# A change to a kernel

A Trainium2 kernel in Tile for eight cores. Each change is traced through the code before it is run; then its result is given, and at the end why.

## The inputs

From the reference program:

~~~python
kernel_name = 'mk_perceiver_d1_seqx_r2_6412f3'
~~~

The reference program's inputs, by name, type and shape, before any split over the cores:

~~~text
x: bfloat16 [1, 512, 1024]
ctx_512: bfloat16 [1, 8192, 256]
L0_xattn_Wq: bfloat16 [1024, 1024]
L0_xattn_Wkv_expand: bfloat16 [2048, 256]
L0_xattn_Wout: bfloat16 [1024, 1024]
L0_attn_w_gate: bfloat16 [5632, 1024]
L0_attn_norm_gate: bfloat16 [1024]
L0_attn_w_down: bfloat16 [1024, 2816]
L0_attn_norm_down: bfloat16 [2816]
L0_ffn_rms_weight: bfloat16 [1024]
L0_ffn_router_w: bfloat16 [1024, 8]
L0_ffn_w_gate: bfloat16 [8, 1024, 512]
L0_ffn_w_up: bfloat16 [8, 1024, 512]
L0_ffn_w_down: bfloat16 [8, 512, 1024]
L0_ffn_sw_gate: bfloat16 [1024, 512]
L0_ffn_sw_up: bfloat16 [1024, 512]
L0_ffn_sw_down: bfloat16 [512, 1024]
~~~

## The kernel

This version passes the check below.

~~~python
from concourse import mybir
import concourse.bass as bass
from concourse.masks import make_identity
BF = mybir.dt.bfloat16
F32 = mybir.dt.float32
I32 = mybir.dt.int32
ALU = mybir.AluOpType
ACT = mybir.ActivationFunctionType
AX = mybir.AxisListType
G = [list(range(8))]
MAGIC = 12582912.0
ALL = ("core_a", "core_b", "hbm")
CAP = 32
MAN = {mybir.EngineType.PE, mybir.EngineType.DVE, mybir.EngineType.Activation, mybir.EngineType.SP}
def input_shard_spec():
    return {
        "L0_xattn_Wq": (ALL, None),
        "L0_xattn_Wout": (ALL, None),
        "L0_attn_w_down": (None, ALL),
        "L0_attn_norm_down": (ALL,),
    }
def bcast(ap, p):
    return bass.AP(ap.tensor, ap.offset, [[0, p]] + [list(d) for d in ap.ap])
def kernel(tc, ins, outs):
    nc = tc.nc
    pid = nc.partition_id()
    V, A, T, PL = nc.vector, nc.scalar, nc.tensor, nc.gpsimd
    share = {
        "gn": ("gn", 1), "yb": ("gn", 1),
        "probs": ("R", 1), "yr": ("R", 1),
        "woT": ("W", 1), "xa": ("W", 1),
        "pT": ("J", 1),
        "xT": ("A", 1), "qnT": ("A", 1), "wab": ("WAB", 1), "wdab": ("WAB", 1), "swg": ("WAB", 1),
        "xt": ("xt", 1), "swd": ("xt", 1), "wqc": ("wqc", 1), "z2": ("wqc", 1), "wq": ("wq", 1), "zr": ("wq", 1), "junk": ("junk", 1), "x3": ("junk", 1), "er": ("A", 1), "sd": ("J", 1), "eb": ("gn", 1),
        "fe_g": ("eg", 1), "eg": ("eg", 1), "fe_u": ("eu", 1), "eu": ("eu", 1), "fe_d": ("ed", 1), "ed": ("ed", 1),
    }
    with tc.sbuf_pool(name="sb", bufs=1) as sb, tc.psum_pool(name="ps", bufs=1) as ps, tc.manual_schedule(engines=MAN):
        def S(name, shape, dt=BF):
            tag, bufs = share.get(name, (name, 1))
            return sb.tile(shape, dt, name=name, tag=tag, bufs=bufs)
        def SB(name, shape, dt, tag, bufs=2):
            return sb.tile(shape, dt, name=name, tag=tag, bufs=bufs)
        def P(name, shape=None, dt=F32, tag="mm", bufs=5):
            return ps.tile(shape or [128, 512], dt, name=name, tag=tag, bufs=bufs)
        def PT(name, shape):
            return ps.tile(shape, BF, name=name, tag="tp", bufs=2)
        def exch(dst, src, pat, kind, stream=None):
            with tc.collective(replica_groups=G, shared_outs=[dst], sems=1, stream=stream) as cc:
                (r,) = cc.sems
                inc = cc.remote_dma_broadcast_einops(dst, src, remote_sem=r, **{kind: pat})
                cc.wait_inc(r, inc, acquire=[dst])
        def after(inst, dep):
            tc.add_manual_dep(
                inst.ins, dep.ins.name,
                mybir.DependencyInfo(mybir.DependencyClass.Sync, mybir.DependencyReason.DATA),
                reason="hold the load",
            )
        def load(out, in_, dep=None, eng=None):
            i = (eng or nc.sync).dma_start(out=out, in_=in_)
            if dep is not None:
                after(i, dep)
            return i
        lo, hi = slice(0, 64), slice(64, 128)
        halves = (lo, hi)
        zb = S("zb", [128, 512])
        V.memset(zb[:], 0.0)
        def warm(n):
            p = P("warm")
            for _ in range(n):
                T.matmul(p[:], lhsT=zb[:, :128], rhs=zb[:], start=True, stop=True)
        wq = S("wq", [128, 1024])
        load(wq[:], ins["L0_xattn_Wq"][:, :])
        xs = S("xs", [128, 512])
        for h in range(2):
            load(xs[halves[h], :], ins["x"][0][bass.ds(pid * 64, 64), 512 * h : 512 * h + 512], eng=nc.scalar)
        dum = S("dum", [1, 1], F32)
        A.activation(dum[:], zb[:1, :1], ACT.Exp)
        ctx = S("ctx", [128, 4, 256])
        load(ctx[:], ins["ctx_512"][0, 0:512, :].rearrange("(a p) f -> p a f", p=128))
        xt = S("xt", [128, 4, 1024])
        load(xt[:, 3, :], ins["x"][0][384:512, :])
        wkv = S("wkv", [128, 2, 256])
        load(wkv[:, 0, :], ins["L0_xattn_Wkv_expand"][bass.ds(pid * 128, 128), :])
        load(wkv[:, 1, :], ins["L0_xattn_Wkv_expand"][bass.ds(pid * 128 + 1024, 128), :])
        for i in (2, 1, 0):
            load(xt[:, i, :], ins["x"][0][128 * i : 128 * i + 128, :])
        wo = S("wo", [128, 1024])
        load(wo[:], ins["L0_xattn_Wout"][:, :])
        gn = S("gn", [128, 6, 1024])
        wg_in = ins["L0_attn_w_gate"]
        def load_gn(h, part, dep=None):
            r0 = pid * 352 + 2816 * h
            if part == 0:
                load(gn[:, 3 * h : 3 * h + 2, :], wg_in[bass.ds(r0, 256), :].rearrange("(a p) f -> p a f", p=128), dep)
            else:
                load(gn[:96, 3 * h + 2, :], wg_in[bass.ds(r0 + 256, 96), :], dep)
        identf = S("identf", [128, 128], F32)
        make_identity(nc, identf[:])
        ident = S("ident", [128, 128])
        V.tensor_copy(ident[:], identf[:])
        mhalf = S("mhalf", [128, 4], F32)
        PL.memset(mhalf[:], -0.5)
        phalf = S("phalf", [128, 4], F32)
        PL.memset(phalf[:], 0.5)
        def power(name, in_ap, n, e):
            o = S(name, [128, n], F32)
            PL.tensor_tensor(out=o[:], in0=in_ap, in1=e[:, :n], op=ALU.pow)
            return o
        def lnstats(name, src):
            st = S(name + "_st", [128, 12], F32)
            V.bn_stats(st[:, 0:6], src)
            V.tensor_copy(st[lo, 6:12], st[hi, 0:6])
            V.tensor_copy(st[hi, 6:12], st[lo, 0:6])
            mv = S(name + "_mv", [128, 2], F32)
            V.bn_aggr(mv[:], st[:])
            return mv
        def transpose_halves(name, src):
            pt = PT(name + "_p", [128, 4, 2, 64])
            for kk in range(4):
                T.transpose(pt[:, kk].rearrange("p h i -> p (h i)"), src[:, 128 * kk : 128 * kk + 128], ident[:])
            o = S(name, [128, 8, 64])
            V.tensor_copy(o[:].rearrange("p (h kk) i -> p kk h i", h=2), pt[:])
            return o
        zf = S("zf", [128, 128], F32)
        PL.memset(zf[:], 0.0)
        maskf = S("maskf", [128, 128], F32)
        PL.affine_select(out=maskf[:], in_=zf[:], pattern=[[-1, 128]], compare_op=ALU.is_ge, fill=-1e30, base=0, channel_multiplier=1)
        mask = S("mask", [128, 128])
        PL.tensor_copy(mask[:], maskf[:])
        onesf = S("onesf", [128, 128], F32)
        PL.memset(onesf[:], 1.0)
        ones = S("ones", [128, 128])
        PL.memset(ones[:], 1.0)
        trif = S("trif", [64, 64], F32)
        PL.affine_select(out=trif[:], in_=onesf[:64, :64], pattern=[[1, 64]], compare_op=ALU.is_gt, fill=0.0, base=0, channel_multiplier=-1)
        tri = S("tri", [64, 64])
        PL.tensor_copy(tri[:], trif[:])
        iota = S("iota", [128, CAP], F32)
        PL.iota(iota[:], pattern=[[1, CAP]], base=0, channel_multiplier=0, allow_small_or_imprecise_dtypes=True)
        mod16 = S("mod16", [128, 16], F32)
        V.tensor_reduce(out=mod16[:], in_=identf[:].rearrange("q (r p) -> q p r", p=16), axis=AX.X, op=ALU.add)
        sel = S("sel", [128, 4, 64])
        PL.memset(sel[:], 0.0)
        for t in range(4):
            PL.tensor_copy(sel[:, t, t::4], mod16[:])
        rsx = S("rsx", [64, 8, 1], F32)
        rsq = S("rsq", [128, 4, 1], F32)
        def ln1_stats():
            mv1 = lnstats("ln1", xs[:])
            v1 = S("v1", [128, 1], F32)
            V.tensor_scalar(v1[:], mv1[:, 1:2], 1e-5, 64.0, op0=ALU.add, op1=ALU.mult)
            rs1 = power("rs1", v1[:], 1, mhalf)
            exch(rsx[:], rs1[:64], "R p f -> S p R f", "repeat")
        warm(8)
        junk = S("junk", [128, 1024])
        wqm = S("wqm", [128, 1], F32)
        A.activation(junk[:], wq[:], ACT.Copy, scale=1.0 / 1024, accum_out=wqm[:])
        wqc = S("wqc", [128, 1024])
        got_q = V.tensor_scalar(wqc[:], wq[:], wqm[:], None, op0=ALU.subtract)
        def evac2(dst, pt, n):
            i = V.tensor_copy(dst[:, : n // 2], pt[:, : n // 2])
            A.copy(dst[:, n // 2 :], pt[:, n // 2 :])
            return i
        U16 = mybir.dt.uint16
        ctxT = S("ctxT", [128, 2, 512])
        wqT = S("wqT", [128, 8, 128])
        wkvT = S("wkvT", [128, 2, 2, 128])
        xT = S("xT", [128, 4, 8, 128])
        qT = S("qT", [128, 512])
        kT = S("kT", [128, 512])
        vv = S("vv", [128, 4, 128])
        probs = S("probs", [128, 2, 4, 512])
        nmx = S("nmx", [128, 8], F32)
        nmb = S("nmb", [128, 8], F32)
        ssum = S("ssum", [128, 8], F32)
        rsum = S("rsum", [128, 8], F32)
        dia = S("dia", [128, 8, 128])
        pT = S("pT", [128, 2, 4, 512])
        wab = S("wab", [128, 6, 1024])
        po = P("po", tag="acc", bufs=1)
        pabs = P("pabs")
        st = {}
        def tr_ctx():
            pt = PT("ctxT_p", [128, 2, 512])
            for k in range(2):
                for a in range(4):
                    T.transpose(pt[:, k, 128 * a : 128 * a + 128], ctx[:, a, 128 * k : 128 * k + 128], ident[:])
            evac2(ctxT, pt, 2)
        marks = []
        def tr_rows(name, dst, src):
            pt = PT(name, [128, 8, 128])
            for k in range(8):
                T.transpose(pt[:, k, :], src[:, 128 * k : 128 * k + 128], ident[:])
            marks.append(evac2(dst, pt, 8))
        def tr_wkv():
            pt = PT("wkvT_p", [128, 2, 2, 128])
            for k in range(2):
                for j in range(2):
                    T.transpose(pt[:, k, j, :], wkv[:, j, 128 * k : 128 * k + 128], ident[:])
            V.tensor_copy(wkvT[:], pt[:])
        def tr_x(i):
            tr_rows(f"xT_p{i}", xT[:, i], xt[:, i, :])
        def q_proj(i):
            pq = P(f"pq{i}", [128, 128])
            for k in range(8):
                T.matmul(pq[:], lhsT=wqT[:, k, :], rhs=xT[:, i, k, :], start=(k == 0), stop=(k == 7))
            V.tensor_copy(qT[:, 128 * i : 128 * i + 128], pq[:])
        def s_pe(i):
            n = 128 * (i + 1)
            for h in range(2):
                hp = halves[h]
                p_s = P(f"s{h}{i}")
                T.matmul(p_s[:, :n], lhsT=qT[hp, 128 * i : n], rhs=kT[hp, 0:n], start=True, stop=False)
                T.matmul(p_s[:, n - 128 : n], lhsT=ident[:], rhs=mask[:], start=False, stop=True)
                st["s", i, h] = p_s
        def mx(i):
            n = 128 * (i + 1)
            for h in range(2):
                c = 2 * i + h
                V.tensor_reduce(out=nmx[:, c : c + 1], in_=st["s", i, h][:, :n], axis=AX.X, op=ALU.max, negate=True)
            if i == 3:
                V.tensor_copy(rsq[lo], rsx[:, 0::2])
                V.tensor_copy(rsq[hi], rsx[:, 1::2])
            V.tensor_scalar_mul(nmb[:, 2 * i : 2 * i + 2], nmx[:, 2 * i : 2 * i + 2], rsq[:, i, :])
        def ex(i):
            n = 128 * (i + 1)
            for h in range(2):
                c = 2 * i + h
                A.activation(probs[:, h, i, :n], st["s", i, h][:, :n], ACT.Exp, bias=nmb[:, c : c + 1], scale=rsq[:, i, :], accum_out=ssum[:, c : c + 1])
        def rc(i):
            for h in range(2):
                c = 2 * i + h
                V.reciprocal(rsum[:, c : c + 1], ssum[:, c : c + 1])
                V.tensor_scalar(dia[:, c, :], ident[:], rsum[:, c : c + 1], None, op0=ALU.mult)
        def tp_pe(i):
            for h in range(2):
                c = 2 * i + h
                p_t = P(f"pt{h}{i}")
                for j in range(i + 1):
                    T.matmul(p_t[:, 128 * j : 128 * j + 128], lhsT=probs[:, h, i, 128 * j : 128 * j + 128], rhs=dia[:, c, :], start=True, stop=True)
                st["t", i, h] = p_t
        def ev_p(i):
            n = 128 * (i + 1)
            V.tensor_copy(pT[:, 0, i, :n], st["t", i, 0][:, :n])
            A.copy(pT[:, 1, i, :n], st["t", i, 1][:, :n])
        def p_v(i):
            for j in range(i + 1):
                for h in range(2):
                    T.matmul(po[halves[h], 128 * i : 128 * i + 128], lhsT=vv[:, j, 64 * h : 64 * h + 64], rhs=pT[:, h, i, 128 * j : 128 * j + 128], start=(j == 0), stop=(j == i))
        def abs_and(i):
            p = 96 if i % 3 == 2 else 128
            V.tensor_scalar(wab[:p, i, :].bitcast(U16), gn[:p, i, :].bitcast(U16), 0x7FFF, None, op0=ALU.bitwise_and)
        def abs_pe(i):
            p = 96 if i % 3 == 2 else 128
            for c in range(2):
                T.matmul(pabs[:], lhsT=ones[:p, :], rhs=wab[:p, i, 512 * c : 512 * c + 512], start=(i == 0 and c == 0), stop=(i == 5 and c == 1))
        tr_ctx()
        tr_rows("wqT_p", wqT, wqc)
        ln1_stats()
        tr_x(3)
        tr_wkv()
        for h in range(2):
            for part in range(2):
                load_gn(h, part, marks[1])
        q_proj(3)
        pk = P("pk")
        for k in range(2):
            T.matmul(pk[:], lhsT=wkvT[:, k, 0, :], rhs=ctxT[:, k, :], start=(k == 0), stop=(k == 1))
        A.copy(kT[:], pk[:])
        tr_x(2)
        s_pe(3)
        pv = P("pv", [128, 4, 128])
        for a in range(4):
            for k in range(2):
                T.matmul(pv[:, a, :], lhsT=ctxT[:, k, 128 * a : 128 * a + 128], rhs=wkvT[:, k, 1, :], start=(k == 0), stop=(k == 1))
        mx(3)
        ex(3)
        q_proj(2)
        tr_x(1)
        A.copy(vv[:], pv[:])
        s_pe(2)
        q_proj(1)
        mx(2)
        ex(2)
        tr_x(0)
        rc(3)
        tp_pe(3)
        s_pe(1)
        ev_p(3)
        q_proj(0)
        woT_l = S("woT_l", [128, 8, 128])
        tr_rows("woT_p", woT_l, wo)
        woT = S("woT", [128, 8, 8, 128])
        exch(woT[:], woT_l[:], "R p k o -> S p R k o", "repeat")
        mx(1)
        ex(1)
        rc(2)
        tp_pe(2)
        s_pe(0)
        abs_and(0)
        ev_p(2)
        mx(0)
        ex(0)
        p_v(3)
        rc(1)
        abs_and(1)
        tp_pe(1)
        abs_pe(0)
        abs_and(2)
        ev_p(1)
        p_v(2)
        abs_pe(1)
        rc(0)
        abs_and(3)
        tp_pe(0)
        ev_p(0)
        p_v(1)
        abs_pe(2)
        p_v(0)
        abs_and(4)
        at = S("at", [128, 8, 64])
        V.tensor_copy(at[:], po[:].rearrange("p (s t) -> p s t", s=8))
        aT = S("aT", [128, 8, 64])
        exch(aT[:], at[:], "R p S t -> S p R t", "rearrange")
        abs_and(5)
        for i in (3, 4, 5):
            abs_pe(i)
        wst = S("wst", [128, 1], F32)
        A.activation(junk[:, :512], pabs[:], ACT.Copy, accum_out=wst[:])
        wsta = S("wsta", [128, 8], F32)
        exch(wsta[:], wst[:], "R p f -> S p (R f)", "repeat")
        A.activation(dum[:], zb[:1, :1], ACT.Silu)
        def wmean(name, allsum, n):
            s = S(name + "_s", [128, 1], F32)
            V.tensor_reduce(out=s[:], in_=allsum[:], axis=AX.X, op=ALU.add)
            m = S(name + "_m", [128, 3], F32)
            V.tensor_scalar(m[:, 0:1], s[:], 1.0 / n, 1e-5, op0=ALU.mult, op1=ALU.max)
            V.reciprocal(m[:, 1:2], m[:, 0:1])
            V.tensor_scalar_mul(m[:, 2:3], m[:, 0:1], -1.0)
            return m
        def ternary(w, m):
            p = w.shape[0]
            V.tensor_scalar(w, w, m[:p, 2:3], m[:p, 0:1], op0=ALU.max, op1=ALU.min)
            V.tensor_scalar(w, w, m[:p, 1:2], 192.0, op0=ALU.mult, op1=ALU.add)
        wmg = wmean("wmg", wsta, 5632 * 1024)
        for w in (gn[:, 0:2, :], gn[:96, 2, :]):
            ternary(w, wmg)
        warm(4)
        x2 = S("x2", [128, 512], F32)
        py = P("py", tag="acc", bufs=1)
        for k in range(8):
            for h in range(2):
                got_at = T.matmul(py[halves[h], :], lhsT=aT[:, k, :], rhs=woT[:, 4 * h : 4 * h + 4, k, :], start=(k == 0), stop=(k == 7))
        V.tensor_add(x2[:], py[:], xs[:])
        ngb = S("ngb", [128, 512])
        for h in range(2):
            load(ngb[halves[h], :], bcast(ins["L0_attn_norm_gate"][512 * h : 512 * h + 512], 64), got_q)
        wdn = S("wdn", [128, 8, 352])
        load(wdn[:], ins["L0_attn_w_down"].rearrange("(a p) f -> p a f", p=128), got_at)
        ndb = S("ndb", [128, 352])
        load(ndb[:], bcast(ins["L0_attn_norm_down"][:], 128), got_at)
        rwb = S("rwb", [128, 512])
        for h in range(2):
            load(rwb[halves[h], :], bcast(ins["L0_ffn_rms_weight"][512 * h : 512 * h + 512], 64), got_at)
        rtw = S("rtw", [128, 8, 8])
        load(rtw[:], ins["L0_ffn_router_w"].rearrange("(a p) e -> p a e", p=128), got_at)
        eg = S("eg", [128, 8, 512])
        load(eg[:], ins["L0_ffn_w_gate"][bass.ds(pid, 1)].rearrange("o (a p) f -> p (o a) f", p=128), got_at)
        mv2 = lnstats("ln2", x2[:])
        v2 = S("v2", [128, 1], F32)
        PL.tensor_scalar(v2[:], mv2[:, 1:2], 1.0 + 1e-8, 1e-13, op0=ALU.mult, op1=ALU.add)
        sq2 = power("sq2", v2[:], 1, phalf)
        fl2 = S("fl2", [128, 1], F32)
        PL.tensor_scalar(fl2[:], sq2[:], 1e-5, 0.0, op0=ALU.mult, op1=ALU.add)
        c2 = power("c2", v2[:], 1, mhalf)
        z2 = S("z2", [128, 512], F32)
        V.scalar_tensor_tensor(out=z2[:], in0=x2[:], scalar=mv2[:, 0:1], in1=ngb[:], op0=ALU.subtract, op1=ALU.mult)
        am2 = S("am2", [128, 2], F32)
        V.tensor_reduce(out=am2[:, 0:1], in_=z2[:], axis=AX.X, op=ALU.max, apply_absolute_value=True)
        V.tensor_copy(am2[lo, 1:2], am2[hi, 0:1])
        V.tensor_copy(am2[hi, 1:2], am2[lo, 0:1])
        am2m = S("am2m", [128, 1], F32)
        V.tensor_max(am2m[:], am2[:, 0:1], am2[:, 1:2])
        a2 = S("a2", [128, 1], F32)
        V.tensor_scalar(a2[:], am2m[:], fl2[:], 1.0 / 127.0, op0=ALU.max, op1=ALU.mult)
        sc2 = S("sc2", [128, 1], F32)
        V.reciprocal(sc2[:], a2[:])
        zr = S("zr", [128, 512], F32)
        V.tensor_scalar(zr[:], z2[:], sc2[:], MAGIC, op0=ALU.mult, op1=ALU.add)
        qn = S("qn", [128, 512])
        V.tensor_scalar_sub(qn[:], zr[:], MAGIC)
        qnT_l = transpose_halves("qnT_l", qn)
        dq1 = S("dq1", [64, 1], F32)
        V.tensor_mul(dq1[:], a2[:64], c2[:64])
        pdq = P("pdq", [16, 4])
        for t in range(4):
            T.matmul(pdq[:, t : t + 1], lhsT=identf[:64, t:64:4], rhs=dq1[:], start=True, stop=True)
        dq16 = S("dq16", [16, 4], F32)
        V.tensor_copy(dq16[:], pdq[:])
        dqx = S("dqx", [128, 4], F32)
        qnT = S("qnT", [128, 8, 8, 64])
        exch(qnT[:], qnT_l[:], "R p k t -> S p k R t", "repeat")
        exch(dqx[:], dq16[:], "R p t -> S (R p) t", "repeat")
        for w in (gn[:, 3:5, :], gn[:96, 5, :]):
            ternary(w, wmg)
        gT = S("gT", [128, 8, 2, 352])
        def gate_T(k):
            pt = PT(f"gT_p{k}", [128, 2, 352])
            for h in range(2):
                for j in range(3):
                    n = 128 if j < 2 else 96
                    T.transpose(pt[:, h, 128 * j : 128 * j + n], gn[:n, 3 * h + j, 128 * k : 128 * k + 128], ident[:n, :n])
            A.activation(gT[:, k, :, :], pt[:], ACT.Copy, bias=-192.0)
        dqa = S("dqa", [128, 4], F32)
        V.tensor_scalar_mul(dqa[:], dqx[:], wmg[:, 0:1])
        hw = S("hw", [128, 4, 352], F32)
        fst = S("fst", [128, 4, 2], F32)
        fsa = S("fsa", [128, 4, 8, 2], F32)
        s3 = S("s3", [128, 4], F32)
        dq3 = S("dq3", [128, 4], F32)
        hqT = S("hqT", [128, 4, 3, 128])
        hq = S("hq", [128, 4, 352])
        yb = S("yb", [128, 4, 1024])
        yr = S("yr", [128, 4, 1024])
        marks.clear()
        dT = S("dT", [128, 3, 1024])
        def down_T(j):
            n = 128 if j < 2 else 96
            pt = PT(f"dT_p{j}", [128, 1024])
            for a in range(8):
                T.transpose(pt[:n, 128 * a : 128 * a + 128], wdn[:, a, 128 * j : 128 * j + n], ident[:])
            A.activation(dT[:n, j, :], pt[:n, :], ACT.Copy, bias=-192.0)
        def ffn1(t):
            pg = P(f"pg{t}", [128, 352])
            pu = P(f"pu{t}", [128, 352])
            for k in range(8):
                l = qnT[:, k, :, :].rearrange("p r t -> p (r t)")[:, t::4]
                if t == 0:
                    if k == 0:
                        gate_T(0)
                    if k < 7:
                        gate_T(k + 1)
                mm = T.matmul(pg[:], lhsT=l, rhs=gT[:, k, 0, :], start=(k == 0), stop=(k == 7))
                if k == 0:
                    marks.append(mm)
                T.matmul(pu[:], lhsT=l, rhs=gT[:, k, 1, :], start=(k == 0), stop=(k == 7))
            return pg, pu
        def post1(t, pg, pu):
            sg = SB(f"sg{t}", [128, 352], F32, "sg")
            A.activation(sg[:], pg[:], ACT.Silu, scale=dqa[:, t : t + 1])
            hh = SB(f"hh{t}", [128, 352], F32, "hh")
            V.scalar_tensor_tensor(out=hh[:], in0=pu[:], scalar=dqa[:, t : t + 1], in1=sg[:], op0=ALU.mult, op1=ALU.mult)
            jk = SB(f"jk{t}", [128, 352], BF, "jk")
            A.activation(jk[:], hh[:], ACT.Square, accum_out=fst[:, t, 0:1])
            V.tensor_mul(hw[:, t, :], hh[:], ndb[:])
            V.tensor_reduce(out=fst[:, t, 1:2], in_=hw[:, t, :], axis=AX.X, op=ALU.max, apply_absolute_value=True)
        def send_stats(t0, t1):
            exch(fsa[:, t0:t1], fst[:, t0:t1], "R p t f -> S p t R f", "repeat")
        def stats(t0, t1):
            n = t1 - t0
            ssq = S(f"ssq{t0}", [128, n], F32)
            V.tensor_reduce(out=ssq[:], in_=fsa[:, t0:t1, :, 0], axis=AX.X, op=ALU.add)
            v3 = S(f"v3{t0}", [128, n], F32)
            V.tensor_scalar(v3[:], ssq[:], 1.0 / 2816, 1e-8, op0=ALU.mult, op1=ALU.add)
            r3 = power(f"r3{t0}", v3[:], n, mhalf)
            amx = S(f"amx{t0}", [128, n], F32)
            V.tensor_reduce(out=amx[:], in_=fsa[:, t0:t1, :, 1], axis=AX.X, op=ALU.max)
            sq3 = S(f"sq3{t0}", [128, n], F32)
            V.scalar_tensor_tensor(out=sq3[:], in0=v3[:], scalar=1e-5, in1=r3[:], op0=ALU.mult, op1=ALU.mult)
            a3 = S(f"a3{t0}", [128, n], F32)
            V.tensor_max(a3[:], sq3[:], amx[:])
            V.tensor_scalar_mul(a3[:], a3[:], 1.0 / 127.0)
            V.reciprocal(s3[:, t0:t1], a3[:])
            V.scalar_tensor_tensor(out=dq3[:, t0:t1], in0=a3[:], scalar=wmd[:, 0:1], in1=r3[:], op0=ALU.mult, op1=ALU.mult)
        def quant(t):
            hr = SB(f"hr{t}", [128, 352], F32, "hr")
            V.tensor_scalar(hr[:], hw[:, t, :], s3[:, t : t + 1], MAGIC, op0=ALU.mult, op1=ALU.add)
            V.tensor_scalar_sub(hq[:, t, :], hr[:], MAGIC)
        def tr_h(t):
            pt = PT(f"hq_p{t}", [128, 3, 128])
            for j in range(3):
                n = 128 if j < 2 else 96
                T.transpose(pt[:n, j, :], hq[:, t, 128 * j : 128 * j + n], ident[:])
            A.copy(hqT[:, t, 0:2, :], pt[:, 0:2, :])
            V.tensor_copy(hqT[:96, t, 2, :], pt[:96, 2, :])
        def ffn2(t):
            for hf in range(2):
                pd = P(f"pd{t}{hf}")
                for j in range(3):
                    n = 128 if j < 2 else 96
                    T.matmul(pd[:], lhsT=hqT[:n, t, j, :], rhs=dT[:n, j, 512 * hf : 512 * hf + 512], start=(j == 0), stop=(j == 2))
                o = yb[:, t, 512 * hf : 512 * hf + 512]
                if hf == 0:
                    A.mul(o, pd[:], dq3[:, t : t + 1])
                else:
                    V.tensor_scalar_mul(o, pd[:], dq3[:, t : t + 1])
        def send_y(t0, t1):
            exch(yr[:, t0:t1], yb[:, t0:t1], "R (S p) t f -> S (R p) t f", "rearrange")
        wdab = S("wdab", [128, 8, 352])
        V.tensor_scalar(wdab[:].bitcast(U16), wdn[:].bitcast(U16), 0x7FFF, None, op0=ALU.bitwise_and)
        p0 = ffn1(0)
        pdab = P("pdab", [128, 352])
        for a in range(8):
            T.matmul(pdab[:], lhsT=ones[:], rhs=wdab[:, a, :], start=(a == 0), stop=(a == 7))
        wsd = S("wsd", [128, 1], F32)
        A.activation(wdab[:, 0, :], pdab[:], ACT.Copy, accum_out=wsd[:])
        wsda = S("wsda", [128, 8], F32)
        exch(wsda[:], wsd[:], "R p f -> S p (R f)", "repeat")
        post1(0, *p0)
        p1 = ffn1(1)
        post1(1, *p1)
        send_stats(0, 2)
        wmd = wmean("wmd", wsda, 2816 * 1024)
        ternary(wdn[:], wmd)
        p2 = ffn1(2)
        post1(2, *p2)
        down_T(0)
        down_T(1)
        down_T(2)
        send_stats(2, 3)
        p3 = ffn1(3)
        stats(0, 2)
        quant(0)
        quant(1)
        post1(3, *p3)
        send_stats(3, 4)
        tr_h(0)
        tr_h(1)
        ffn2(0)
        stats(2, 3)
        quant(2)
        tr_h(2)
        ffn2(1)
        send_y(0, 2)
        ffn2(2)
        stats(3, 4)
        quant(3)
        tr_h(3)
        ffn2(3)
        send_y(2, 4)
        def halfload(dst, src, a, deps):
            r = src.rearrange("(a p) f -> p a f", p=128)
            n = a // 2
            for i in range(2):
                load(dst[:, n * i : n * i + n, :], r[:, n * i : n * i + n, :], deps[i])
        eu = S("eu", [128, 8, 512])
        euv = ins["L0_ffn_w_up"][bass.ds(pid, 1)].rearrange("o (a p) f -> p (o a) f", p=128)
        edv = ins["L0_ffn_w_down"][bass.ds(pid, 1)].rearrange("o (a p) f -> p (o a) f", p=128)
        load(eu[:], euv, marks[0])
        ed = S("ed", [128, 4, 1024])
        load(ed[:], edv, marks[1])
        swg = S("swg", [128, 8, 512])
        load(swg[:], ins["L0_ffn_sw_gate"].rearrange("(a p) f -> p a f", p=128), marks[2])
        swu = S("swu", [128, 8, 512])
        load(swu[:], ins["L0_ffn_sw_up"].rearrange("(a p) f -> p a f", p=128), marks[3])
        swd = S("swd", [128, 4, 1024])
        load(swd[:], ins["L0_ffn_sw_down"].rearrange("(a p) f -> p a f", p=128), marks[3])
        x3 = S("x3", [128, 512], F32)
        pz = P("pz", tag="acc", bufs=1)
        for t in range(4):
            for h in range(2):
                T.matmul(pz[halves[h], :], lhsT=sel[:, t, :], rhs=yr[:, t, 512 * h : 512 * h + 512], start=(t == 0), stop=(t == 3))
        V.tensor_add(x3[:], pz[:], x2[:])
        warm(6)
        mv3 = lnstats("ln3", x3[:])
        v4 = S("v4", [128, 1], F32)
        PL.tensor_scalar(v4[:], mv3[:, 1:2], 1.0 + 1e-6, 1e-11, op0=ALU.mult, op1=ALU.add)
        c3 = power("c3", v4[:], 1, mhalf)
        z3 = S("z3", [128, 512])
        V.scalar_tensor_tensor(out=z3[:], in0=x3[:], scalar=mv3[:, 0:1], in1=rwb[:], op0=ALU.subtract, op1=ALU.mult)
        hT = transpose_halves("hT", z3)
        hn = S("hn", [128, 512])
        V.tensor_scalar_mul(hn[:], z3[:], c3[:])
        plg = P("plg", [128, 8])
        for k in range(8):
            for h in range(2):
                T.matmul(plg[halves[h], :], lhsT=hT[:, k, :], rhs=rtw[:, k, :], start=(k == 0), stop=(k == 7))
        lg = S("lg", [128, 8], F32)
        V.tensor_scalar_mul(lg[:], plg[:], c3[:])
        l8 = S("l8", [128, 8], F32)
        V.max(l8[:], lg[:])
        mk = S("mk", [128, 8])
        V.tensor_scalar(mk[:], lg[:], l8[:, 1:2], None, op0=ALU.is_ge)
        prk = P("prk", [128, 8])
        for h in range(2):
            T.matmul(prk[halves[h], :], lhsT=tri[:], rhs=mk[:64, :], start=True, stop=True)
        rk = S("rk", [128, 8], F32)
        V.scalar_tensor_tensor(out=rk[:], in0=mk[:], scalar=-1000.0, in1=prk[:], op0=ALU.mult, op1=ALU.add)
        V.tensor_scalar_add(rk[:], rk[:], 1000.0)
        pm_ = S("pmat", [128, 8, CAP])
        V.tensor_tensor(
            out=pm_[:],
            in0=iota[:].unsqueeze(1).to_broadcast([128, 8, CAP]),
            in1=rk[:].unsqueeze(2).to_broadcast([128, 8, CAP]),
            op=ALU.is_equal,
        )
        sd = S("sd", [128, 8, 8, CAP])
        for kp in range(4):
            pdsp = P(f"pdsp{kp}", [128, 2, 8, CAP])
            for kk in range(2):
                k = 2 * kp + kk
                h, c = k // 4, k % 4
                T.matmul(pdsp[:, kk], lhsT=hn[halves[h], 128 * c : 128 * c + 128], rhs=pm_[halves[h], :, :], start=True, stop=True)
            o = sd[:, :, 2 * kp : 2 * kp + 2, :].rearrange("p e k s -> p k e s")
            if kp % 2 == 0:
                V.tensor_copy(o, pdsp[:])
            else:
                A.copy(o, pdsp[:])
        rd = S("rd", [128, 8, 8, CAP])
        exch(rd[:], sd[:], "R p S k s -> S p R k s", "rearrange")
        dl = S("dl", [128, 1], F32)
        V.tensor_sub(dl[:], l8[:, 0:1], l8[:, 1:2])
        th = S("th", [128, 1], F32)
        A.activation(th[:], dl[:], ACT.Tanh, scale=0.5)
        w1 = S("w1", [128, 1], F32)
        V.tensor_scalar(w1[:], th[:], 0.5, 0.5, op0=ALU.mult, op1=ALU.add)
        w2 = S("w2", [128, 1], F32)
        V.tensor_scalar(w2[:], th[:], -0.5, 0.5, op0=ALU.mult, op1=ALU.add)
        wa = S("wa", [128, 8], F32)
        V.tensor_scalar(wa[:], lg[:], l8[:, 0:1], w1[:], op0=ALU.is_equal, op1=ALU.mult)
        wb = S("wb", [128, 8], F32)
        V.tensor_scalar(wb[:], lg[:], l8[:, 1:2], w2[:], op0=ALU.is_equal, op1=ALU.mult)
        V.tensor_add(wa[:], wa[:], wb[:])
        pw = S("pw", [64, 8, CAP])
        V.tensor_tensor(out=pw[:], in0=pm_[:64], in1=wa[:64].unsqueeze(2).to_broadcast([64, 8, CAP]), op=ALU.mult)
        ptw = PT("ptw", [128, 2, 64])
        for a in range(2):
            T.transpose(ptw[:, a, :], pw[:].rearrange("p e s -> p (e s)")[:, a::2], ident[:64, :64])
        pwT = S("pwT", [128, 2, 64])
        V.tensor_copy(pwT[:], ptw[:])
        wov = S("wov", [128, 8], F32)
        V.scalar_tensor_tensor(out=wov[:], in0=rk[:], scalar=CAP - 0.5, in1=wa[:], op0=ALU.is_gt, op1=ALU.mult)
        ovc = S("ovc", [64, 1], F32)
        V.tensor_reduce(out=ovc[:], in_=wov[:64], axis=AX.X, op=ALU.max)
        V.tensor_scalar(ovc[:], ovc[:], 0.0, None, op0=ALU.is_gt)
        pov = P("pov", [1, 1])
        T.matmul(pov[:], lhsT=ovc[:], rhs=onesf[:64, 0:1], start=True, stop=True)
        ovi = S("ovi", [1, 1], I32)
        V.tensor_copy(ovi[:], pov[:])
        def local_gu(name, wg, wu):
            p = P(name)
            for k in range(8):
                T.matmul(p[lo, :], lhsT=hT[:, k, :], rhs=wg[:, k, :], start=(k == 0), stop=(k == 7))
                T.matmul(p[hi, :], lhsT=hT[:, k, :], rhs=wu[:, k, :], start=(k == 0), stop=(k == 7))
            g = SB(name + "g", [64, 512], F32, "lgu_g", 1)
            A.activation(g[:], p[lo, :], ACT.Silu, scale=c3[:64])
            hh = SB(name + "h", [64, 512], BF, "lgu_h", 1)
            V.scalar_tensor_tensor(out=hh[:], in0=p[hi, :], scalar=c3[64:128], in1=g[:], op0=ALU.mult, op1=ALU.mult)
            return hh
        def local_down(name, hh, wd):
            pt = PT(name + "_p", [128, 4, 64])
            for f in range(4):
                T.transpose(pt[:, f, :], hh[:, 128 * f : 128 * f + 128], ident[:64, :64])
            hhT = SB(name + "T", [128, 4, 64], BF, "lgu_T", 1)
            V.tensor_copy(hhT[:], pt[:])
            p = P(name)
            for f in range(4):
                for h in range(2):
                    T.matmul(p[halves[h], :], lhsT=hhT[:, f, :], rhs=wd[:, f, 512 * h : 512 * h + 512], start=(f == 0), stop=(f == 3))
            return p
        shh = local_gu("psh", swg, swu)
        he = S("he", [128, 4, 8 * CAP])
        x4 = S("x4", [128, 512], F32)
        for f in range(4):
            pe_ = P(f"pe{f}", [128, 2, 8 * CAP])
            for k in range(8):
                T.matmul(pe_[:, 0, :], lhsT=eg[:, k, 128 * f : 128 * f + 128], rhs=rd[:, :, k, :], start=(k == 0), stop=(k == 7))
            for k in range(8):
                T.matmul(pe_[:, 1, :], lhsT=eu[:, k, 128 * f : 128 * f + 128], rhs=rd[:, :, k, :], start=(k == 0), stop=(k == 7))
            sg = SB(f"esg{f}", [128, 8 * CAP], BF, "esg")
            A.activation(sg[:], pe_[:, 0, :], ACT.Silu)
            V.tensor_mul(he[:, f, :], pe_[:, 1, :], sg[:])
            if f == 2:
                psd = local_down("psd", shh, swd)
                V.tensor_add(x4[:], psd[:], x3[:])
        eb = S("eb", [128, 2, 2, 512])
        er = S("er", [128, 2, 2, 512])
        for hf in range(2):
            cs = slice(512 * hf, 512 * hf + 512)
            for a in range(2):
                pd = P(f"md{a}{hf}")
                for f in range(4):
                    T.matmul(pd[:], lhsT=he[:, f, a::2], rhs=ed[:, f, cs], start=(f == 0), stop=(f == 3))
                if a == 0:
                    A.copy(eb[:, hf, a, :], pd[:])
                else:
                    V.tensor_copy(eb[:, hf, a, :], pd[:])
            exch(er[:, hf], eb[:, hf], "R (S p) a d -> S (R p) a d", "rearrange")
        n_over = nc.values_load(ovi[:1, :1], min_val=0, max_val=64)
        with tc.If(n_over > 0, name="over"):
            for e in range(8):
                feg = S("fe_g", [128, 8, 512])
                load(feg[:], ins["L0_ffn_w_gate"][e].rearrange("(a p) f -> p a f", p=128))
                feu = S("fe_u", [128, 8, 512])
                load(feu[:], ins["L0_ffn_w_up"][e].rearrange("(a p) f -> p a f", p=128))
                fed = S("fe_d", [128, 4, 1024])
                load(fed[:], ins["L0_ffn_w_down"][e].rearrange("(a p) f -> p a f", p=128))
                fh = local_gu(f"fgu{e}", feg, feu)
                pf = local_down(f"fdn{e}", fh, fed)
                V.scalar_tensor_tensor(out=x4[:], in0=pf[:], scalar=wov[:, e : e + 1], in1=x4[:], op0=ALU.mult, op1=ALU.add)
        pc = P("pc", tag="acc", bufs=1)
        xo = S("xo", [128, 512])
        xa = S("xa", [128, 8, 512])
        for h in range(2):
            for a in range(2):
                T.matmul(pc[halves[h], :], lhsT=pwT[:, a, :], rhs=er[:, h, a, :], start=(a == 0), stop=(a == 1))
            V.tensor_add(xo[halves[h]], pc[halves[h]], x4[halves[h]])
            exch(xa[halves[h]], xo[halves[h]], "R p f -> S p R f", "repeat")
            load(outs[0][0][:, 512 * h : 512 * h + 512].rearrange("(r p) f -> p r f", p=64), xa[halves[h]], eng=nc.sync if h == 0 else nc.scalar)
~~~

## The check

Each version is built for the chip and then run in the instruction-level simulator with its race detector on. The run must end, and the outputs must be finite and agree with the reference within bounds. A version can fail by a data race, a semaphore race, a deadlock, NaN or inf, wrong values, a read of memory that it has not written, or a refusal by the build. The simulator fills memory that was never written with NaN and refuses most reads of bytes that still belong to an earlier tile. Tile gives a tile its slot at its first write; tiles of one tag take their slots in the order in which the code first writes them, while other ready work may be reordered; a deadlock over slots is found when the kernel is built. The race detector takes semaphore waits and drains, with what follows from them, as order. Queue order serves between TensorE's matmuls and transposes, except in the row-tile case below; on another engine it does not order a compute instruction's write after an earlier compute instruction's read, whatever the distance. It also counts as data races, when nothing orders them, two engines on one PSUM bank and 32-partition quadrant, reads included; two matmuls from different row tiles of one tiling mode into one bank and quadrant; and two Pool instructions in which different Q7 cores both read or both write the same 16 partitions, the cores being counted from each operand's start partition. A wait on an engine's compute instruction covers its earlier compute instructions. Most reads of SBUF or PSUM bytes last written under another tensor's name are refused, padding included.

## Change 1, to the kernel above

~~~diff
--- before.py
+++ after.py
@@ -23,7 +23,8 @@
     return bass.AP(ap.tensor, ap.offset, [[0, p]] + [list(d) for d in ap.ap])
 def kernel(tc, ins, outs):
     nc = tc.nc
-    pid = nc.partition_id()
+    pid = nc.sync.partition_id()
+    pid_a = nc.scalar.partition_id()
     V, A, T, PL = nc.vector, nc.scalar, nc.tensor, nc.gpsimd
     share = {
         "gn": ("gn", 1), "yb": ("gn", 1),
@@ -72,7 +73,7 @@
         load(wq[:], ins["L0_xattn_Wq"][:, :])
         xs = S("xs", [128, 512])
         for h in range(2):
-            load(xs[halves[h], :], ins["x"][0][bass.ds(pid * 64, 64), 512 * h : 512 * h + 512], eng=nc.scalar)
+            load(xs[halves[h], :], ins["x"][0][bass.ds(pid_a * 64, 64), 512 * h : 512 * h + 512], eng=nc.scalar)
         dum = S("dum", [1, 1], F32)
         A.activation(dum[:], zb[:1, :1], ACT.Exp)
         ctx = S("ctx", [128, 4, 256])
@@ -151,7 +152,7 @@
             V.tensor_scalar(v1[:], mv1[:, 1:2], 1e-5, 64.0, op0=ALU.add, op1=ALU.mult)
             rs1 = power("rs1", v1[:], 1, mhalf)
             exch(rsx[:], rs1[:64], "R p f -> S p R f", "repeat")
-        warm(8)
+        warm(10)
         junk = S("junk", [128, 1024])
         wqm = S("wqm", [128, 1], F32)
         A.activation(junk[:], wq[:], ACT.Copy, scale=1.0 / 1024, accum_out=wqm[:])
@@ -200,16 +201,20 @@
             V.tensor_copy(wkvT[:], pt[:])
         def tr_x(i):
             tr_rows(f"xT_p{i}", xT[:, i], xt[:, i, :])
-        def q_proj(i):
-            pq = P(f"pq{i}", [128, 128])
+        def q_pe(i):
+            st["q", i] = P(f"pq{i}", [128, 128])
             for k in range(8):
-                T.matmul(pq[:], lhsT=wqT[:, k, :], rhs=xT[:, i, k, :], start=(k == 0), stop=(k == 7))
+                T.matmul(st["q", i][:], lhsT=wqT[:, k, :], rhs=xT[:, i, k, :], start=(k == 0), stop=(k == 7))
+        def q_ev(i):
+            pq = st["q", i]
             V.tensor_copy(qT[:, 128 * i : 128 * i + 128], pq[:])
         def s_pe(i):
             n = 128 * (i + 1)
             for h in range(2):
                 hp = halves[h]
-                p_s = P(f"s{h}{i}")
+                if h == 0 or i > 1:
+                    bank = P(f"s{h}{i}")
+                p_s = bank if i > 1 else bank[:, 256 * h : 256 * h + 256]
                 T.matmul(p_s[:, :n], lhsT=qT[hp, 128 * i : n], rhs=kT[hp, 0:n], start=True, stop=False)
                 T.matmul(p_s[:, n - 128 : n], lhsT=ident[:], rhs=mask[:], start=False, stop=True)
                 st["s", i, h] = p_s
@@ -235,7 +240,9 @@
         def tp_pe(i):
             for h in range(2):
                 c = 2 * i + h
-                p_t = P(f"pt{h}{i}")
+                if h == 0 or i > 1:
+                    bank = P(f"pt{h}{i}")
+                p_t = bank if i > 1 else bank[:, 256 * h : 256 * h + 256]
                 for j in range(i + 1):
                     T.matmul(p_t[:, 128 * j : 128 * j + 128], lhsT=probs[:, h, i, 128 * j : 128 * j + 128], rhs=dia[:, c, :], start=True, stop=True)
                 st["t", i, h] = p_t
@@ -262,68 +269,69 @@
         for h in range(2):
             for part in range(2):
                 load_gn(h, part, marks[1])
-        q_proj(3)
+        q_pe(3)
+        q_ev(3)
         pk = P("pk")
         for k in range(2):
             T.matmul(pk[:], lhsT=wkvT[:, k, 0, :], rhs=ctxT[:, k, :], start=(k == 0), stop=(k == 1))
         A.copy(kT[:], pk[:])
         tr_x(2)
         s_pe(3)
+        q_pe(2)
+        q_ev(2)
+        tr_x(1)
+        s_pe(2)
+        mx(3)
         pv = P("pv", [128, 4, 128])
         for a in range(4):
             for k in range(2):
                 T.matmul(pv[:, a, :], lhsT=ctxT[:, k, 128 * a : 128 * a + 128], rhs=wkvT[:, k, 1, :], start=(k == 0), stop=(k == 1))
-        mx(3)
+        A.copy(vv[:], pv[:])
+        q_pe(1)
+        q_ev(1)
+        tr_x(0)
         ex(3)
-        q_proj(2)
-        tr_x(1)
-        A.copy(vv[:], pv[:])
-        s_pe(2)
-        q_proj(1)
         mx(2)
+        s_pe(1)
+        q_pe(0)
+        q_ev(0)
         ex(2)
-        tr_x(0)
+        mx(1)
         rc(3)
         tp_pe(3)
-        s_pe(1)
+        s_pe(0)
         ev_p(3)
-        q_proj(0)
+        ex(1)
+        mx(0)
+        rc(2)
+        ex(0)
         woT_l = S("woT_l", [128, 8, 128])
         tr_rows("woT_p", woT_l, wo)
         woT = S("woT", [128, 8, 8, 128])
         exch(woT[:], woT_l[:], "R p k o -> S p R k o", "repeat")
-        mx(1)
-        ex(1)
-        rc(2)
         tp_pe(2)
-        s_pe(0)
+        ev_p(2)
+        rc(1)
+        p_v(3)
+        tp_pe(1)
         abs_and(0)
-        ev_p(2)
-        mx(0)
-        ex(0)
-        p_v(3)
-        rc(1)
+        ev_p(1)
+        rc(0)
+        p_v(2)
+        tp_pe(0)
         abs_and(1)
-        tp_pe(1)
+        ev_p(0)
         abs_pe(0)
+        p_v(1)
         abs_and(2)
-        ev_p(1)
-        p_v(2)
-        abs_pe(1)
-        rc(0)
-        abs_and(3)
-        tp_pe(0)
-        ev_p(0)
-        p_v(1)
-        abs_pe(2)
         p_v(0)
-        abs_and(4)
         at = S("at", [128, 8, 64])
         V.tensor_copy(at[:], po[:].rearrange("p (s t) -> p s t", s=8))
         aT = S("aT", [128, 8, 64])
         exch(aT[:], at[:], "R p S t -> S p R t", "rearrange")
-        abs_and(5)
         for i in (3, 4, 5):
+            abs_and(i)
+        for i in range(1, 6):
             abs_pe(i)
         wst = S("wst", [128, 1], F32)
         A.activation(junk[:, :512], pabs[:], ACT.Copy, accum_out=wst[:])
~~~

### Trace

1. The hunks in order:
 - `pid = nc.sync.partition_id()` and `pid_a = nc.scalar.partition_id()` replace one all-engine value.
 - The `xs` load uses `pid_a`.
 - `warm(8)` becomes `warm(10)`: one PSUM tile of tag "mm".
 - `q_proj` splits into `q_pe` and `q_ev`, passing `st["q", i]`.
 - `s_pe` puts both heads in one bank for i = 0, 1, at columns 0:256 and 256:512.
 - `tp_pe` does the same.
 - The attention sequence is reordered, and `abs_and`/`abs_pe` move later.

2. Partition id. Does any DMA use a value held on another engine? The users of `pid` are the two `wkv` loads, `load_gn`, `eg`, `euv` and `edv`. All go through `load` without `eng`, so through `nc.sync`. The `xs` loads carry `eng=nc.scalar` and `pid_a`. The `outs` store uses neither. Each register matches its issuing engine. `exch` takes no `pid`.

3. `warm(10)`: every matmul has `start=True, stop=True` into one bank that nobody reads. Two more change only time.

4. Slots of tag "mm", five banks; "tp" has 2 and "acc" 1, eight in all. Live sets in code order:
 - warm, pq3 (read by `q_ev(3)`) and pk (read by `A.copy(kT...)`) all end early.
 - `s_pe(3)`: s03, s13. pq2 comes and goes. `s_pe(2)`: s02, s12. Live: 4.
 - `pv`: live 5, in a bank freed by an earlier tile.
 - `q_pe(1)` needs a sixth tile, but `A.copy(vv[:], pv[:])` stands before it and waits only for `pv`'s matmuls.
 - `ex(3)` frees s03 and s13; `s_pe(1)` takes one bank; pq0 another; live s02, s12, s01, pq0 = 4.
 - `ex(2)` frees two; `tp_pe(3)` takes pt03 and pt13; `s_pe(0)` one more: s01, pt03, pt13, s00 = 4.
 - After `ev_p(3)`, `ex(1)` and `ex(0)` all are free. pt02, pt12, pt01, pt00 and pabs follow, never above 5.

5. Could `pv` be forced onto s03's bank? In a strict ring, the order warm, pq3, pk, s03, s13, pq2, s02, s12, pv would put pv in s03's place, and `A.copy(vv...)` precedes `ex(3)` on ScalarE. That would be a cycle. Tile allocates from a pool of free slots, not by rotation, and at `pv` the bank of pq2 is free once `q_ev(2)` has run. No cycle.

6. "tp" tiles: ctxT_p, wqT_p, xT_p3, wkvT_p, xT_p2, xT_p1, xT_p0, woT_p. Each is emptied by the copies that directly follow its transposes. The two slots rotate without a late reader.

7. Producers before readers in the new order:
 - `tr_x(2)` before `q_pe(2)`, `tr_x(1)` before `q_pe(1)`, `tr_x(0)` before `q_pe(0)`.
 - `q_ev(i)` before `s_pe(i)` for 3, 2, 1, 0; `kT` before `s_pe(3)`.
 - `mx(3)` is still the first `mx`, so `rsq` is written before any `ex`.
 - mx, ex, rc, tp_pe, ev_p, p_v run in that order for each i. For i = 0: `mx(0)`, `ex(0)`, `rc(0)`, `tp_pe(0)`, `ev_p(0)`, `p_v(0)`.
 - `vv` is copied before `p_v(3)`.
 Nothing unwritten is read. PE, DVE and ACT waits all point backwards in code order, so no loop forms. Exchanges keep the order rsx, woT, aT, wsta, and `marks[1]` at `load_gn` is still xT_p3's copy.

8. Indices in the shared score bank. i = 1: n = 256; h = 0 writes columns 0:256, its mask 128:256; h = 1 writes 256:512, its mask 384:512. i = 0: n = 128; columns 0:128 and 256:384. `mx` and `ex` read `st["s", i, h][:, :n]` of the same slices. `tp_pe(1)` uses 0:256 and 256:512, and `ev_p` reads `[:, :n]` of each. All lie in one 2 KiB bank.

9. Accumulation bits. Does head 1's `start=True` damage head 0? The Trainium skill's PSUM page says such a start clears the bits, not the data, over the whole bank in the quadrants written. Head 0's mask matmul (`start=False`) is issued before head 1's start, so its group is closed. Head 1's own bits are set when its mask adds. In `tp_pe` every matmul is a complete group. Values stand.

10. Two engines on one bank. `ev_p(1)` now has `V.tensor_copy` and `A.copy` reading one bank, a collision if unordered. Both slices belong to one tile, `bank`, and Tile serializes a same-bank pair of two engines within a tensor. `mx(1)` on DVE and `ex(1)` on ACT are ordered likewise, besides the `nmb` dependency.

11. Row tiles. In `s_pe(1)` the issue is: A0 with `qT[0:64]` (K = 64, row 0), M0 with `ident` (K = 128), A1 with `qT[64:128]` (K = 64, row 64), M1. A0 and A1 are different row tiles of one mode, all 128 output partitions, now in one bank. Queue order does not directly order that pair, and Tile adds no wait. Is there another order? M0 lies between and spans all four row groups, so it is not a row tile beside either. A0 to M0 and M0 to A1 change tiling mode, and the counted race needs one tiling mode. So order follows through M0: A0, M0, A1. The Trainium skill's TensorE page has matmuls start and end in program order, and M0 occupies both halves of the rows, so A0 and A1 cannot stream together. `s_pe(0)` has the same pattern. A detector that compared only the pair would object; one that follows order through M0 would not.

12. `tp_pe` in one bank: `probs` and `dia` both cover 128 partitions, so there is one row tile and queue order serves.

13. Abs part: `abs_and(0..2)`, then 3, 4, 5, each before its `abs_pe`; `abs_pe(0)` starts the group, `abs_pe(5)` stops it. pabs owns its bank, and `wst` reads it afterwards. `p_v` groups in po keep the order 3, 2, 1, 0, with the halves in separate quadrants.

14. Weighing: slots, producers, bits and two-engine reads close. The riskiest new access is head 1's score matmul in head 0's bank, closed by `T.matmul(p_s[:, n - 128 : n], lhsT=ident[:], ...)` standing between the two row tiles. The forecast is a pass; the remaining doubt is a data race at that pair.

Verdict before the run: it passes the check (chance of passing: 66 in 100).

### Result

The version failed with a data race.

~~~text
concourse.bass_interp.WorkerRaceCondition: Worker process crashed during simulation: 1 (exit code 1), 2 (exit code 1), 3 (exit code 1), 4 (exit code 1), 5 (exit code 1), 6 (exit code 1), 8 (exit code 1)
Worker 1 raised bass_rust.PsumBankConflict: PSUM bank conflict (core 0): PE WRITE(s01_357) and the earlier PE WRITE(s01_357) both use PSUM bank 0, partitions 0-31, and nothing orders them: the earlier instruction is PE instruction #210 and engine PE is only synchronized with PE instructions through #192. PSUM collision: two Tensor Engine matmuls from different row tiles (stationary operands at SBUF partitions 0 and 64, tiling mode 64x128) write the same PSUM bank quadrant (partitions 0-127 and 0-127) without ordering. The PE array runs different row tiles of one tiling mode concurrently; on tr [cut]
Prior Instruction I-358 :  PE Matmult out=[dt.float32@s01_357_set:[[512, 128], [1, 256]]] in=[dt.bfloat16@kT_188_set:[[512, 64], [1, 256]], dt.bfloat16@qT_187_set+128:[[512, 64], [1, 128]]] start_tensor_calc=True stop_tensor_calc=False tile_size=(64, 128) tile_position=(0, 0) ldweights=False  layer=timed_kernel
Current Instruction I-360 :  PE Matmult out=[dt.float32@s01_357_set+256:[[512, 128], [1, 256]]] in=[dt.bfloat16@kT_188_set+32768:[[512, 64], [1, 256]], dt.bfloat16@qT_187_set+32896:[[512, 64], [1, 128]]] start_tensor_calc=True stop_tensor_calc=False tile_size=(64, 128) tile_position=(64, 0) ldweights=False  layer=timed_kernel
Prior Instruction Traceback:
File "kernel.py", line 295, in kernel
s_pe(1)
File "kernel.py", line 218, in s_pe
T.matmul(p_s[:, :n], lhsT=qT[hp, 128 * i : n], rhs=kT[hp, 0:n], start=True, stop=False)
~~~

## Trying a fix

Step 11 names the pair but lets M0 order it. The message's prior write I-358, PE #210, is head 0's score matmul at tile position (0, 0); I-360 is head 1's at (64, 0), output offset 256. Both have tile_size (64, 128) and write tile s01. PE is synchronized with itself only through #192, so the ident matmul between them gives no order. The change's `bank[:, 256 * h : 256 * h + 256]` in `s_pe` put both heads in one bank; `s_pe(0)` repeats it. A repair can supply separate banks. `tp_pe` contracts 128 partitions and may keep its shared bank. With two score tiles, s01, s11, pt03, pt13, s00 and s10 would be six against five slots in code order, so `ev_p(3)` moves before `s_pe(0)`.

~~~diff
--- before.py
+++ after.py
@@ -213,7 +213,5 @@
             for h in range(2):
                 hp = halves[h]
-                if h == 0 or i > 1:
-                    bank = P(f"s{h}{i}")
-                p_s = bank if i > 1 else bank[:, 256 * h : 256 * h + 256]
+                p_s = P(f"s{h}{i}")
                 T.matmul(p_s[:, :n], lhsT=qT[hp, 128 * i : n], rhs=kT[hp, 0:n], start=True, stop=False)
                 T.matmul(p_s[:, n - 128 : n], lhsT=ident[:], rhs=mask[:], start=False, stop=True)
@@ -300,6 +298,6 @@
         rc(3)
         tp_pe(3)
+        ev_p(3)
         s_pe(0)
-        ev_p(3)
         ex(1)
         mx(0)
~~~

Each head's score tile now owns a bank, so no two row tiles share one. The new risk is slots: s02, s12, s01, s11 and pq0 make exactly five, then `q_ev(0)` and `ex(2)` free three before `tp_pe(3)`. After `ev_p(3)` the live scores are s01, s11, s00 and s10. The swap changes no engine's own order. A second fault could hide later, most likely at the shared bank of `tp_pe`, but Tile serializes its two readers. A pass is likely. Chance of passing: 87 in 100.

The patched version passed the check.

The run confirms that separate banks for `s01`/`s11` and `s00`/`s10` cure the fault; the patched version was not run on a chip. It adds no wait between the heads, but gives up the score half of the bank sharing, while `tp_pe` keeps its half. No run tested the separate banks without moving `ev_p(3)`, so the need for that move is not proven: its copies could free a slot while TensorE waits. No other place needs mending.

## Why change 1 failed

The deciding rule stands in the check: TensorE queue order serves "except in the row-tile case below", and disjoint columns do not help. Before the change, `P(f"s{h}{i}")` gave each head of every `s_pe(i)` its own bank.

The Trainium skill's PSUM page measures such pairs as error 1004 or silently wrong sums. Whether the 128-row mask matmul would keep this pair apart on a chip was not run.

The trace in hindsight. Step 11 found the exact pair, A0 and A1, then closed it wrongly. It assumed that M0, which "spans all four row groups", hands order on from A0 to A1. M0 is issued by the same queue and is neither a semaphore wait nor a drain. The operand `qT[hp, 128 * i : n]` and the shared `bank` were enough to show the fault. In-order start and end on the TensorE page was used as order although the same page has row tiles running concurrently. Step 14 inherited the error by naming M0's matmul as the closing line.

Step 11 rightly saw that `s_pe(0)` has the same pattern; the patched version separates those heads too. Step 12's close holds: `tp_pe` contracts over 128 partitions, and its sharing remains in the patched version.

To carry over. When two matmuls are packed into one PSUM bank, compare the start partitions and heights of their SBUF operands: different row tiles of one mode need separate banks, outputs in separate 32-partition quadrants, or a real wait or an explicit drain between them, and neither disjoint columns nor a full-height matmul queued between them counts as order for the detector.
